# A change to a kernel

A Trainium2 kernel in raw Bass. Each change is traced through the code before it is run; then its result is given, and at the end why.

## The inputs

From the reference program:

~~~python
kernel_name = 'mk_dlrm_tower_d1_rec_r8_d7e81d'
~~~

The reference program's inputs, by name, type and shape:

~~~text
dense_ctx: float32 [512, 16]
ids: int32 [512, 32]
tbl_0: float32 [1000, 256]
tbl_1: float32 [1000, 256]
tbl_2: float32 [1250, 256]
tbl_3: float32 [12500, 256]
tbl_4: float32 [1000, 256]
tbl_5: float32 [1000, 256]
tbl_6: float32 [1000, 256]
tbl_7: float32 [1000, 256]
tbl_8: float32 [1250, 256]
tbl_9: float32 [1250, 256]
tbl_10: float32 [12500, 256]
tbl_11: float32 [1250, 256]
tbl_12: float32 [1000, 256]
tbl_13: float32 [1000, 256]
tbl_14: float32 [12500, 256]
tbl_15: float32 [12500, 256]
tbl_16: float32 [1000, 256]
tbl_17: float32 [12500, 256]
tbl_18: float32 [12500, 256]
tbl_19: float32 [1000, 256]
tbl_20: float32 [1250, 256]
tbl_21: float32 [12500, 256]
tbl_22: float32 [1250, 256]
tbl_23: float32 [12500, 256]
tbl_24: float32 [1250, 256]
tbl_25: float32 [1000, 256]
tbl_26: float32 [1000, 256]
tbl_27: float32 [1250, 256]
tbl_28: float32 [1250, 256]
tbl_29: float32 [1000, 256]
tbl_30: float32 [1250, 256]
tbl_31: float32 [1250, 256]
W_top1: float32 [512, 512]
b_top1: float32 [512]
W_top2: float32 [512, 256]
b_top2: float32 [256]
W_top3: float32 [256, 1]
~~~

## The kernel

This version passes the check below.

~~~python
from contextlib import ExitStack
import concourse.bass as bass
from concourse import mybir
F32 = mybir.dt.float32
F32R = mybir.dt.float32r
I32 = mybir.dt.int32
ALU = mybir.AluOpType
ACT = mybir.ActivationFunctionType
P = 128
QUAD = 32
def table_bases(rows):
    bases, at = [], 0
    for r in rows:
        bases.append(at)
        at += r
    return bases
def dlrm_tower(nc, ids, row_base, tables, ids_small, small_tables, small_rows, spread, dense_t, identity,
               w1_pairs, w1_dense, b1, w2, b2, w3, out):
    FPG, SMALL = P // QUAD, ids_small.shape[0]
    GROUPS, GPF = ids.shape[1], ids.shape[2]
    F = FPG * GPF + SMALL
    D = tables.shape[1]
    BATCH = ids_small.shape[1]
    JJ, H1 = w1_pairs.shape[1], w1_pairs.shape[2]
    H2 = w2.shape[1]
    ND = dense_t.shape[0]
    CHUNKS = BATCH // P
    GPC = GROUPS // CHUNKS
    KD = D // P
    N1, N2 = H1 // P, H2 // P
    VP, VC = small_rows.shape
    VE = VP // 16 * 16
    SKEW = F + 1
    HALF = F // 2
    AGAIN = HALF - 1
    K1 = F * HALF // P
    TPQ = 4
    QPG = 2
    TPC = P // FPG
    UNITS = [tuple(range(j, min(j + 2, GPF))) for j in range(0, GPF, 2)]
    UPG = len(UNITS)
    PARTS = UPG + 1
    BANKS = 3
    ROW_GROUPS = 6
    LOADS = 2
    HOT_SLOTS = 5
    LOOKUP_LAG = 3
    WARM_UP = 22
    FILLERS = 14
    BIAS_DMAS = 3
    assert D == 2 * P and F == QUAD and H1 == 4 * P and ND == HALF
    assert UPG == 4 and QUAD == QPG * TPQ * FPG
    with ExitStack() as ctx:
        def sb(name, shape, dt=F32):
            return ctx.enter_context(nc.sbuf_tensor(name, shape, dt))
        def psum(name, shape):
            return ctx.enter_context(nc.psum_tensor(name, shape, F32))
        def sem(name):
            return ctx.enter_context(nc.semaphore(name))
        ids_sb = sb("ids_sb", [P, GROUPS, GPF], I32)
        base_sb = sb("base_sb", [P, GPF])
        idx = sb("idx", [P, GROUPS, GPF], I32)
        ids_all = sb("ids_all", [P, SMALL, BATCH], I32)
        small_rows_sb = sb("small_rows_sb", [VP, VC])
        small_sb = sb("small_sb", [VP, SMALL, VC, D])
        warm = sb("warm", [P, 2 * P], F32R)
        warm_out = sb("warm_out", [P, 1])
        small_hi = sb("small_hi", [VP, HOT_SLOTS, D], F32R)
        small_lo = sb("small_lo", [VP, HOT_SLOTS, D], F32R)
        one_hot = sb("one_hot", [VP, HOT_SLOTS, BATCH], F32R)
        looked_up = sb("looked_up", [P, KD, BATCH, SMALL])
        ident = sb("ident", [P, P])
        rows = sb("rows", [P, ROW_GROUPS, GPF, D])
        hi_lo = sb("hi_lo", [P, 2, KD, 2, QUAD * F], F32R)
        hi_hi = sb("hi_hi", [P, 2, TPQ, P])
        sums = sb("sums", [P, TPC, F])
        flipped = sb("flipped", [P, F * F + AGAIN * F])
        both = sb("both", [P, CHUNKS, F * HALF])
        dense_sb = sb("dense_sb", [ND, BATCH])
        dense_turn = sb("dense_turn", [ND, CHUNKS, P])
        packed = sb("packed", [P, K1, P])
        w1_sb = sb("w1_sb", [P, K1, H1])
        b1_sb = sb("b1_sb", [P, N1])
        w2_sb = sb("w2_sb", [P, N1, H2])
        b2_sb = sb("b2_sb", [P, N2])
        w3_sb = sb("w3_sb", [P, N2])
        h1 = sb("h1", [P, N1, P])
        h2 = sb("h2", [P, N2, P])
        y = sb("y", [1, BATCH])
        turned = psum("turned", [P, BANKS, KD, 2 * P])
        gram = psum("gram", [P, 2, TPQ, 2, P])
        p1 = psum("p1", [P, N1, P])
        ids_in = sem("ids_in")
        base_in = sem("base_in")
        rows_in = sem("rows_in")
        small_ids_in = [sem(f"small_ids_in{k}") for k in range(SMALL)]
        small_in = [sem(f"small_in{n}") for n in range(SMALL * LOADS)]
        ident_in = sem("ident_in")
        small_rest_in = [sem(f"small_rest_in{k}") for k in range(SMALL)]
        dense_in = sem("dense_in")
        dense_ordered = sem("dense_ordered")
        dense_turned = sem("dense_turned")
        dense_ready = sem("dense_ready")
        weights_in = sem("weights_in")
        bias_in = sem("bias_in")
        warm_ready = sem("warm_ready")
        idx_ready = sem("idx_ready")
        small_rounded = sem("small_rounded")
        small_split = sem("small_split")
        small_used = sem("small_used")
        looked_act = sem("looked_act")
        looked_dve = sem("looked_dve")
        row_in = [[sem(f"row_in{g}_{j}") for j in range(GPF)] for g in range(ROW_GROUPS)]
        turned_ready = sem("turned_ready")
        parts_rounded = sem("parts_rounded")
        parts_split = sem("parts_split")
        quads_multiplied = sem("quads_multiplied")
        quads_copied = sem("quads_copied")
        quads_summed = sem("quads_summed")
        flip_done = sem("flip_done")
        both_ready = sem("both_ready")
        pack_done = sem("pack_done")
        packed_act = sem("packed_act")
        packed_dve = sem("packed_dve")
        p1_done = sem("p1_done")
        h1_ready = sem("h1_ready")
        h1_dve = sem("h1_dve")
        p2_done = sem("p2_done")
        h2_ready = sem("h2_ready")
        h2_dve = sem("h2_dve")
        p3_done = sem("p3_done")
        y_ready = sem("y_ready")
        out_done = sem("out_done")
        block = ctx.enter_context(nc.Block())
        def part_number(g, i):
            return g * PARTS + 1 + i
        def unit_part(g, i, which):
            part = hi_lo[:, g % 2, :, which, :].rearrange("p k (b f) -> p k b f", f=F)
            return part[:, :, :, UNITS[i][0] * FPG:(UNITS[i][-1] + 1) * FPG]
        def unit_turned(g, i):
            width = len(UNITS[i]) * P
            return turned[:, (g * UPG + i) % BANKS, :, 0:width].rearrange("p k (f b) -> p k b f", b=QUAD)
        def small_part(g, which):
            part = hi_lo[:, g % 2, :, which, :].rearrange("p k (b f) -> p k b f", f=F)
            return part[:, :, :, F - SMALL:]
        def small_rows_of(g):
            return looked_up[:, :, g * QUAD:(g + 1) * QUAD, :]
        def lookup_bank(k, kd):
            return gram[:, k % 2, kd * 2:kd * 2 + 2, :, :].rearrange("p t a b -> p (t a b)")
        def pairs(step):
            whole = flipped[:, :]
            return bass.AP(whole.tensor, whole.offset + step, [whole.ap[0], [SKEW, F - 1], [step, HALF]])
        def packed_block(c, k):
            return both[:, c, k * P:(k + 1) * P]
        def last_pack(k):
            return (p1[:, k, :], turned[:, 0, 0, (k % 2) * P:(k % 2 + 1) * P])[k // 2]
        def last_p1(n):
            return gram[:, n // 2, n % 2 * (TPQ // 2), 0, :]
        def last_p2(n):
            return turned[:, 1 + n, 0, 0:P]
        last_p3 = p1[0:1, 0, :]
        def pair_runs():
            runs = []
            for x in range(JJ):
                for lo in range(0, x + HALF + 1, JJ):
                    first, last = max(lo, x + 1), min(lo + JJ - 1, x + HALF)
                    if first > last:
                        continue
                    at = HALF * x + first - x - 1
                    straight = min((F - 1 - lo) // JJ + 1, K1)
                    runs.append((0, straight, at, (lo // JJ * QUAD + x) * JJ + first % JJ, last - first + 1))
                    if straight < K1:
                        wrapped = lo + straight * JJ - F
                        row = (wrapped // JJ * QUAD + x + straight * JJ + 1) * JJ + first % JJ
                        count = K1 - straight
                        if x + (K1 - 1) * JJ == F - 1:
                            count -= 1
                        if count:
                            runs.append((straight, count, at, row, last - first + 1))
            return runs
        w1_rows = w1_pairs.rearrange("p j n -> (p j) n")
        RUNS = pair_runs()
        W1_DMAS, WEIGHT_DMAS = len(RUNS), len(RUNS) + 2
        def ordered(x):
            return x.rearrange("p (t n) -> p n t", n=FPG)
        @block.sync
        def _(sp):
            sp.dma_start(ids_sb[:, :, :], ids).then_inc(ids_in, 16)
            for k in range(SMALL):
                sp.dma_start(ids_all[:, k, :], ids_small[k:k + 1, :].broadcast_to([P, BATCH])
                             ).then_inc(small_ids_in[k], 16)
                for n in range(LOADS):
                    pieces = slice(n * (VC // LOADS), (n + 1) * (VC // LOADS))
                    sp.dma_start(small_sb[0:VE, k, pieces, :], small_tables[k, 0:VE, pieces, :]
                                 ).then_inc(small_in[k * LOADS + n], 16)
                    if n == 0:
                        sp.dma_start(small_sb[VE:, k, :, :], small_tables[k, VE:, :, :]).then_inc(small_rest_in[k], 16)
                if k == 0:
                    sp.dma_start(dense_sb[:, :], dense_t).then_inc(dense_in, 16)
            for k0, ks, at, row, run in RUNS:
                src = w1_rows[row:row + run, :]
                sp.dma_start(w1_sb[at:at + run, k0:k0 + ks, :],
                             bass.AP(src.tensor, src.offset, [[H1, run], [(QUAD + JJ) * JJ * H1, ks], [1, H1]])
                             ).then_inc(weights_in, 16)
            sp.dma_start(w1_sb[P - ND:, K1 - 1, :], w1_dense).then_inc(weights_in, 16)
            sp.dma_start(w2_sb[:, :, :], w2.rearrange("(k p) n -> p k n", p=P)).then_inc(weights_in, 16)
            sp.dma_start(b1_sb[:, :], b1).then_inc(bias_in, 16)
            sp.dma_start(b2_sb[:, :], b2).then_inc(bias_in, 16)
            sp.dma_start(w3_sb[:, :], w3).then_inc(bias_in, 16)
            sp.wait_ge(y_ready, CHUNKS)
            sp.dma_start(out, y[:, :]).then_inc(out_done, 16)
            sp.wait_ge(out_done, 16)
        @block.gpsimd
        def _(pool):
            for g in range(GROUPS):
                if g < 2:
                    pool.wait_ge(idx_ready, g + 1)
                    nc.gpsimd.nop(nofuse=True)
                if g >= ROW_GROUPS:
                    pool.wait_ge(turned_ready, (g - ROW_GROUPS + 1) * UPG)
                    nc.gpsimd.nop(nofuse=True)
                for j in range(GPF):
                    pool.indirect_dma_start(rows[:, g % ROW_GROUPS, j, :], None, tables,
                                            bass.IndirectOffsetOnAxis(idx[:, g, j:j + 1], 0)
                                            ).then_inc(row_in[g % ROW_GROUPS][j], 16)
        @block.tensor
        def _(pe):
            def look_up(k):
                for v in range(VC):
                    piece = k * VC + v
                    pe.wait_ge(small_split, piece + 1)
                    for part, operand in enumerate((small_hi, small_lo)):
                        for kd in range(KD):
                            if v == 0 and part == 0 and k >= 2:
                                pe.wait_ge((looked_act, looked_dve)[kd], k - 1)
                            last = nc.tensor.matmul(lookup_bank(k, kd),
                                                    operand[:, piece % HOT_SLOTS, kd * P:(kd + 1) * P],
                                                    one_hot[:, piece % HOT_SLOTS, :],
                                                    start=(v == 0 and part == 0), stop=(v == VC - 1 and part == 1))
                    last.then_inc(small_used, 1)
            def turn(g, i):
                u = g * UPG + i
                if u >= BANKS:
                    before = u - BANKS
                    pe.wait_ge(parts_split, part_number(before // UPG, before % UPG) + 1)
                for n, j in enumerate(UNITS[i]):
                    pe.wait_ge(row_in[g % ROW_GROUPS][j], 16 * (g // ROW_GROUPS + 1))
                    for kd in range(KD):
                        last = nc.tensor.transpose(turned[:, u % BANKS, kd, n * P:(n + 1) * P],
                                                   rows[:, g % ROW_GROUPS, j, kd * P:(kd + 1) * P], ident[:, :])
                last.then_inc(turned_ready, 1)
            def multiply(g, q):
                if q == 0:
                    pe.wait_ge(parts_split, (g + 1) * PARTS)
                if g:
                    pe.wait_ge(quads_summed, (g - 1) * QPG + q + 1)
                for t in range(TPQ):
                    cols = slice((q * TPQ + t) * P, (q * TPQ + t + 1) * P)
                    for kd in range(KD):
                        last = nc.tensor.matmul(gram[:, q, t, :, :], hi_lo[:, g % 2, kd, 0, cols],
                                                hi_lo[:, g % 2, kd, :, cols], start=(kd == 0), stop=(kd == KD - 1))
                last.then_inc(quads_multiplied, 1)
            def pack(c):
                pe.wait_ge(both_ready, c + 1)
                pe.wait_ge(dense_ready, 1)
                if c:
                    pe.wait_ge(y_ready, c)
                for k in range(K1):
                    last = nc.tensor.transpose(p1[:, k, :], packed_block(c, k), ident[:, :])
                last.then_inc(pack_done, 1)
            def first_layer(c):
                pe.wait_ge(packed_act, c + 1)
                pe.wait_ge(weights_in, 16 * WEIGHT_DMAS)
                for n in range(N1):
                    for k in range(K1):
                        last = nc.tensor.matmul(p1[:, n, :], w1_sb[:, k, n * P:(n + 1) * P], packed[:, k, :],
                                                start=(k == 0), stop=(k == K1 - 1))
                last.then_inc(p1_done, 1)
            def second_layer(c):
                pe.wait_ge(h1_ready, c + 1)
                for n in range(N2):
                    for k in range(N1):
                        last = nc.tensor.matmul(p1[:, n, :], w2_sb[:, k, n * P:(n + 1) * P], h1[:, k, :],
                                                start=(k == 0), stop=(k == N1 - 1))
                last.then_inc(p2_done, 1)
            def third_layer(c):
                pe.wait_ge(h2_ready, c + 1)
                for k in range(N2):
                    last = nc.tensor.matmul(p1[0:1, 2, :], w3_sb[:, k:k + 1], h2[:, k, :],
                                            start=(k == 0), stop=(k == N2 - 1))
                last.then_inc(p3_done, 1)
            pe.wait_ge(warm_ready, 1)
            for _ in range(WARM_UP):
                nc.tensor.matmul(turned[:, 0, 0, :], warm[:, 0:P], warm[:, :], start=True, stop=True)
            for k in range(SMALL):
                look_up(k)
                if k == 2:
                    pe.wait_ge(ident_in, 16)
                    pe.wait_ge(dense_ordered, 1)
                    for c in range(CHUNKS):
                        last = nc.tensor.transpose(p1[:, c, 0:ND], dense_turn[:, c, :], ident[0:ND, 0:ND])
                    last.then_inc(dense_turned, 1)
            pe.wait_ge(looked_act, SMALL)
            pe.wait_ge(looked_dve, SMALL)
            for g in range(GROUPS):
                done = g // GPC - 1
                turn(g, 0)
                if g:
                    multiply(g - 1, 0)
                turn(g, 1)
                if g:
                    multiply(g - 1, 1)
                if done >= 0 and g % GPC == 1:
                    pack(done)
                turn(g, 2)
                if done >= 0 and g % GPC == 1:
                    first_layer(done)
                if done >= 0 and g % GPC == 2:
                    second_layer(done)
                turn(g, 3)
                if done >= 0 and g % GPC == 2:
                    third_layer(done)
            for q in range(QPG):
                multiply(GROUPS - 1, q)
            for _ in range(FILLERS):
                nc.tensor.matmul(turned[:, 1, 0, :], hi_lo[:, 0, 0, 0, 0:P], hi_lo[:, 0, 0, 0, 0:2 * P],
                                 start=True, stop=True)
            c = CHUNKS - 1
            pe.wait_ge(both_ready, c + 1)
            pe.wait_ge(y_ready, c)
            for k in range(K1):
                last = nc.tensor.transpose(last_pack(k), packed_block(c, k), ident[:, :])
                if k % 2:
                    last.then_inc(pack_done, 1)
            for k in range(K1):
                pe.wait_ge((packed_act, packed_dve)[k // 2], (c + 1, 1)[k // 2])
                for n in range(N1):
                    last = nc.tensor.matmul(last_p1(n), w1_sb[:, k, n * P:(n + 1) * P], packed[:, k, :],
                                            start=(k == 0), stop=(k == K1 - 1))
                    if k == K1 - 1:
                        last.then_inc(p1_done, 1)
            for k in range(N1):
                pe.wait_ge((h1_ready, h1_dve)[k % 2], (c + k // 2 + 1, k // 2 + 1)[k % 2])
                for n in range(N2):
                    last = nc.tensor.matmul(last_p2(n), w2_sb[:, k, n * P:(n + 1) * P], h1[:, k, :],
                                            start=(k == 0), stop=(k == N1 - 1))
                    if k == N1 - 1:
                        last.then_inc(p2_done, 1)
            for k in range(N2):
                pe.wait_ge((h2_ready, h2_dve)[k], (c + 1, 1)[k])
                last = nc.tensor.matmul(last_p3, w3_sb[:, k:k + 1], h2[:, k, :], start=(k == 0), stop=(k == N2 - 1))
            last.then_inc(p3_done, 1)
        @block.scalar
        def _(act):
            def copy(dst, src):
                return nc.scalar.activation(dst, src, ACT.Copy)
            def round_small_table(k):
                for v in range(VC):
                    piece = k * VC + v
                    if v % (VC // LOADS) == 0:
                        act.wait_ge(small_in[k * LOADS + v * LOADS // VC], 16)
                    if v == 0:
                        act.wait_ge(small_rest_in[k], 16)
                    if piece >= HOT_SLOTS:
                        act.wait_ge(small_used, piece - HOT_SLOTS + 1)
                    copy(small_hi[:, piece % HOT_SLOTS, :], small_sb[:, k, v, :]).then_inc(small_rounded, 1)
                    if v == LOOKUP_LAG and k:
                        copy_looked(k - 1)
                    if v == LOOKUP_LAG and k == 1:
                        act.wait_ge(dense_in, 16)
                        copy(dense_turn[:, :, :].rearrange("p c (n t) -> p c n t", n=FPG),
                             dense_sb[:, :].rearrange("p (c t n) -> p c n t", n=FPG, c=CHUNKS)).then_inc(dense_ordered, 1)
                    if v == LOOKUP_LAG + 1 and k == 3:
                        act.wait_ge(dense_turned, 1)
                        copy(both[:, :, F * HALF - ND:], p1[:, 0:CHUNKS, 0:ND]).then_inc(dense_ready, 1)
            def copy_looked(k):
                act.wait_ge(small_used, k * VC + VC)
                copy(looked_up[:, 0, :, k], lookup_bank(k, 0)).then_inc(looked_act, 1)
            def round_small(g):
                if g >= 2:
                    act.wait_ge(quads_multiplied, (g - 1) * QPG)
                copy(small_part(g, 0), small_rows_of(g)).then_inc(parts_rounded, 1)
            def round_unit(g, i):
                act.wait_ge(turned_ready, g * UPG + i + 1)
                copy(unit_part(g, i, 0), unit_turned(g, i)).then_inc(parts_rounded, 1)
            def copy_quad(g, q):
                act.wait_ge(quads_multiplied, g * QPG + q + 1)
                if g:
                    act.wait_ge(quads_summed, (g - 1) * QPG + q + 1)
                copy(hi_hi[:, q, :, :], gram[:, q, :, 0, :]).then_inc(quads_copied, 1)
            def copy_packed(c):
                act.wait_ge(pack_done, c + 1)
                if c:
                    act.wait_ge(p1_done, c)
                copy(packed[:, :, :], p1[:, :, :]).then_inc(packed_act, 1)
            def finish_h1(c):
                act.wait_ge(p1_done, c + 1)
                act.wait_ge(bias_in, 16 * BIAS_DMAS)
                if c:
                    act.wait_ge(p2_done, c)
                for n in range(N1):
                    last = nc.scalar.activation(h1[:, n, :], p1[:, n, :], ACT.Relu, bias=b1_sb[:, n:n + 1])
                last.then_inc(h1_ready, 1)
            def finish_h2(c):
                act.wait_ge(p2_done, c + 1)
                if c:
                    act.wait_ge(p3_done, c)
                for n in range(N2):
                    last = nc.scalar.activation(h2[:, n, :], p1[:, n, :], ACT.Relu, bias=b2_sb[:, n:n + 1])
                last.then_inc(h2_ready, 1)
            def finish_y(c):
                act.wait_ge(p3_done, c + 1)
                copy(ordered(y[:, c * P:(c + 1) * P]), p1[0:1, 2, :].rearrange("p (n t) -> p n t", n=FPG)
                     ).then_inc(y_ready, 1)
            act.dma_start(base_sb[:, :], row_base).then_inc(base_in, 16)
            act.dma_start(small_rows_sb[:, :], small_rows).then_inc(rows_in, 16)
            act.dma_start(ident[:, :], identity).then_inc(ident_in, 16)
            act.wait_ge(warm_ready, 1)
            copy(warm_out[:, :], warm[:, 0:1].bitcast(F32))
            for k in range(SMALL):
                round_small_table(k)
            copy_looked(SMALL - 1)
            act.wait_ge(looked_act, SMALL)
            act.wait_ge(looked_dve, SMALL)
            for g in range(GROUPS):
                done = g // GPC - 1
                round_small(g)
                round_unit(g, 0)
                if g:
                    copy_quad(g - 1, 0)
                round_unit(g, 1)
                if g:
                    copy_quad(g - 1, 1)
                if done >= 0 and g % GPC == 1:
                    copy_packed(done)
                round_unit(g, 2)
                if done >= 0 and g % GPC == 1:
                    finish_h1(done)
                if done >= 0 and g % GPC == 2:
                    finish_h2(done)
                round_unit(g, 3)
                if done >= 0 and g % GPC == 2:
                    finish_y(done)
            for q in range(QPG):
                copy_quad(GROUPS - 1, q)
            c = CHUNKS - 1
            act.wait_ge(pack_done, c + 1)
            act.wait_ge(p1_done, c)
            copy(packed[:, 0:K1 // 2, :], p1[:, 0:K1 // 2, :]).then_inc(packed_act, 1)
            act.wait_ge(p2_done, c)
            for n in range(0, N1, 2):
                act.wait_ge(p1_done, c + n + 1)
                nc.scalar.activation(h1[:, n, :], last_p1(n), ACT.Relu, bias=b1_sb[:, n:n + 1]).then_inc(h1_ready, 1)
            act.wait_ge(p2_done, c + 1)
            act.wait_ge(p3_done, c)
            nc.scalar.activation(h2[:, 0, :], last_p2(0), ACT.Relu, bias=b2_sb[:, 0:1]).then_inc(h2_ready, 1)
        @block.vector
        def _(dve):
            def split_small_table(k):
                dve.wait_ge(small_ids_in[k], 16)
                for v in range(VC):
                    piece = k * VC + v
                    if piece >= HOT_SLOTS:
                        dve.wait_ge(small_used, piece - HOT_SLOTS + 1)
                    nc.vector.tensor_scalar(one_hot[:, piece % HOT_SLOTS, :], ids_all[0:VP, k, :],
                                            small_rows_sb[:, v:v + 1], None, ALU.is_equal)
                    dve.wait_ge(small_rounded, piece + 1)
                    nc.vector.tensor_tensor(small_lo[:, piece % HOT_SLOTS, :], small_sb[:, k, v, :],
                                            small_hi[:, piece % HOT_SLOTS, :].bitcast(F32), ALU.subtract
                                            ).then_inc(small_split, 1)
                    if v == LOOKUP_LAG and k:
                        copy_looked(k - 1)
            def copy_looked(k):
                dve.wait_ge(small_used, k * VC + VC)
                nc.vector.tensor_copy(looked_up[:, 1, :, k], lookup_bank(k, 1)).then_inc(looked_dve, 1)
            def split_small(g):
                dve.wait_ge(parts_rounded, g * PARTS + 1)
                nc.vector.tensor_tensor(small_part(g, 1), small_rows_of(g), small_part(g, 0).bitcast(F32),
                                        ALU.subtract).then_inc(parts_split, 1)
            def split_unit(g, i):
                dve.wait_ge(parts_rounded, part_number(g, i) + 1)
                nc.vector.tensor_tensor(unit_part(g, i, 1), unit_turned(g, i), unit_part(g, i, 0).bitcast(F32),
                                        ALU.subtract).then_inc(parts_split, 1)
            def sum_quad(g, q):
                dve.wait_ge(quads_copied, g * QPG + q + 1)
                t0 = (g % GPC * QPG + q) * TPQ
                for n in range(FPG):
                    lanes = slice(QUAD * n, QUAD * (n + 1))
                    last = nc.vector.scalar_tensor_tensor(out=sums[lanes, t0:t0 + TPQ, :],
                                                          in0=hi_hi[lanes, q, :, lanes], scalar=0.5,
                                                          in1=gram[lanes, q, :, 1, lanes],
                                                          op0=ALU.mult, op1=ALU.add)
                last.then_inc(quads_summed, 1)
            def flip(c):
                dve.wait_ge(quads_summed, (c + 1) * GPC * QPG)
                by_field = sums[:, :, :].rearrange("p t j -> p j t")
                nc.vector.transpose(flipped[:, F * F - 1:(F + AGAIN) * F - 1].rearrange("p (j i) -> p j i", i=F),
                                    by_field[:, 0:AGAIN, :]).then_inc(flip_done, 1)
                dve.wait_ge(flip_done, 2 * c + 1)
                nc.vector.transpose(flipped[:, 0:F * F].rearrange("p (j i) -> p j i", i=F), by_field
                                    ).then_inc(flip_done, 1)
                dve.wait_ge(flip_done, 2 * c + 2)
                nc.vector.tensor_tensor(both[:, c, 0:F * HALF - ND].rearrange("p (i s) -> p i s", s=HALF),
                                        pairs(1), pairs(F), ALU.add).then_inc(both_ready, 1)
            nc.vector.memset(warm[:, :].bitcast(F32), 0.0).then_inc(warm_ready, 1)
            dve.wait_ge(ids_in, 16)
            dve.wait_ge(base_in, 16)
            nc.vector.tensor_tensor(idx[:, 0, :], ids_sb[:, 0, :], base_sb[:, :], ALU.add).then_inc(idx_ready, 1)
            nc.vector.tensor_tensor(idx[:, 1:, :], ids_sb[:, 1:, :],
                                    base_sb[:, None, :].broadcast_to([P, GROUPS - 1, GPF]), ALU.add
                                    ).then_inc(idx_ready, 1)
            dve.wait_ge(rows_in, 16)
            for k in range(SMALL):
                split_small_table(k)
            copy_looked(SMALL - 1)
            dve.wait_ge(looked_act, SMALL)
            dve.wait_ge(looked_dve, SMALL)
            for g in range(GROUPS):
                split_small(g)
                split_unit(g, 0)
                if g:
                    sum_quad(g - 1, 0)
                split_unit(g, 1)
                if g:
                    sum_quad(g - 1, 1)
                if g and g % GPC == 0:
                    flip(g // GPC - 1)
                split_unit(g, 2)
                split_unit(g, 3)
            for q in range(QPG):
                sum_quad(GROUPS - 1, q)
            c = CHUNKS - 1
            flip(c)
            dve.wait_ge(pack_done, c + 2)
            dve.wait_ge(p1_done, c)
            nc.vector.tensor_copy(packed[:, K1 // 2:, :], turned[:, 0, 0, :].rearrange("p (k b) -> p k b", b=P)
                                  ).then_inc(packed_dve, 1)
            dve.wait_ge(bias_in, 16 * BIAS_DMAS)
            dve.wait_ge(p2_done, c)
            for n in range(1, N1, 2):
                dve.wait_ge(p1_done, c + n + 1)
                nc.vector.tensor_scalar(h1[:, n, :], last_p1(n), b1_sb[:, n:n + 1], 0.0, ALU.add,
                                        ALU.max).then_inc(h1_dve, 1)
            dve.wait_ge(p2_done, c + 2)
            nc.vector.tensor_scalar(h2[:, 1, :], last_p2(1), b2_sb[:, 1:2], 0.0, ALU.add,
                                    ALU.max).then_inc(h2_dve, 1)
            dve.wait_ge(p3_done, c + 1)
            nc.vector.tensor_copy(ordered(y[:, c * P:]), last_p3.rearrange("p (n t) -> p n t", n=FPG)
                                  ).then_inc(y_ready, 1)
def kernel(**inputs):
    import numpy as np
    import concourse.bacc as bacc
    from concourse.bass_utils import run_bass_kernel_spmd
    n_small, pieces = 4, 8
    ids = np.asarray(inputs["ids"])
    batch, fields = ids.shape
    tables = [np.asarray(inputs[f"tbl_{f}"]) for f in range(fields)]
    w1, w2, w3 = (np.asarray(inputs[f"W_top{n}"]) for n in (1, 2, 3))
    n_pairs = fields * (fields - 1) // 2
    by_size = sorted(range(fields), key=lambda f: len(tables[f]))
    small = sorted(by_size[:n_small])
    gathered = [f for f in range(fields) if f not in small]
    at = np.array(gathered + small)
    v = len(tables[small[0]])
    assert all(len(tables[f]) == v for f in small) and v % pieces == 0 and v // pieces <= P
    per_gather = P // QUAD
    ids_gathered = ids[:, gathered].reshape(batch // QUAD, QUAD, -1, per_gather).transpose(3, 1, 0, 2)
    base = np.array(table_bases([len(tables[f]) for f in gathered]), np.float32)
    i, j = np.meshgrid(at, at, indexing="ij")
    a, b = np.minimum(i, j), np.maximum(i, j)
    row = np.where(i == j, n_pairs, a * fields - a * (a + 1) // 2 + b - a - 1)
    padded = np.concatenate([w1[:n_pairs], np.zeros((1, w1.shape[1]), w1.dtype)])
    order = row.reshape(fields, P // QUAD, -1).transpose(1, 0, 2).reshape(P, -1)
    arrays = {
        "ids": np.ascontiguousarray(ids_gathered.reshape(P, batch // QUAD, -1)),
        "row_base": np.repeat(base.reshape(-1, per_gather).T, QUAD, axis=0),
        "tables": np.concatenate([tables[f] for f in gathered]),
        "ids_small": np.ascontiguousarray(ids[:, small].T),
        "small_tables": np.stack([tables[f] for f in small]).reshape(n_small, v // pieces, pieces, -1),
        "small_rows": np.arange(v, dtype=np.float32).reshape(-1, pieces),
        "spread": np.repeat(np.eye(n_small, dtype=np.float32)[:, :, None], v // pieces, axis=2),
        "dense_t": np.ascontiguousarray(np.asarray(inputs["dense_ctx"]).T),
        "identity": np.eye(P, dtype=np.float32),
        "w1_pairs": padded[order],
        "w1_dense": w1[n_pairs:],
        "b1": np.ascontiguousarray(np.asarray(inputs["b_top1"]).reshape(-1, P).T),
        "w2": w2,
        "b2": np.ascontiguousarray(np.asarray(inputs["b_top2"]).reshape(-1, P).T),
        "w3": np.ascontiguousarray(w3[:, 0].reshape(-1, P).T),
    }
    nc = bacc.Bacc("TRN2", target_bir_lowering=False, num_devices=1)
    args = [nc.dram_tensor(name, a.shape, mybir.dt.from_np(a.dtype), kind="ExternalInput").ap()
            for name, a in arrays.items()]
    out = nc.dram_tensor("out", (1, batch), F32, kind="ExternalOutput").ap()
    dlrm_tower(nc, *args, out)
    result = run_bass_kernel_spmd(nc, [arrays], core_ids=[0]).results[0]["out"]
    return result.reshape(-1, 1)
~~~

## The check

Each version is built for the chip and then run in the instruction-level simulator with its race detector on. The run must end, and the outputs must be finite and agree with the reference within bounds. A version can fail by a data race, a semaphore race, a deadlock, NaN or inf, wrong values, a read of memory that it has not written, or a refusal by the build. The simulator fills memory that was never written with NaN and refuses most reads of bytes that still belong to an earlier tile.

## Change 1, to the kernel above

~~~diff
--- before.py
+++ after.py
@@ -32,21 +32,23 @@
     VE = VP // 16 * 16
     SKEW = F + 1
     HALF = F // 2
-    AGAIN = HALF - 1
     K1 = F * HALF // P
     TPQ = 4
     QPG = 2
     TPC = P // FPG
     UNITS = [tuple(range(j, min(j + 2, GPF))) for j in range(0, GPF, 2)]
     UPG = len(UNITS)
-    PARTS = UPG + 1
     BANKS = 3
+    ACT_UNITS, DVE_UNITS = (0, 2), (1, 3)
+    ACT_PARTS, DVE_PARTS = len(ACT_UNITS) + 1, len(DVE_UNITS)
+    ACT_LANES, DVE_LANES = (0, 1), (2, 3)
     ROW_GROUPS = 6
-    LOADS = 2
+    LOADS = (4, 2, 2, 2)
     HOT_SLOTS = 5
     LOOKUP_LAG = 3
-    WARM_UP = 22
-    FILLERS = 14
+    WARM_UP = 30
+    FILLERS = 16
+    FIRST_ROWS = HALF + 1
     BIAS_DMAS = 3
     assert D == 2 * P and F == QUAD and H1 == 4 * P and ND == HALF
     assert UPG == 4 and QUAD == QPG * TPQ * FPG
@@ -71,10 +73,9 @@
         looked_up = sb("looked_up", [P, KD, BATCH, SMALL])
         ident = sb("ident", [P, P])
         rows = sb("rows", [P, ROW_GROUPS, GPF, D])
-        hi_lo = sb("hi_lo", [P, 2, KD, 2, QUAD * F], F32R)
-        hi_hi = sb("hi_hi", [P, 2, TPQ, P])
-        sums = sb("sums", [P, TPC, F])
-        flipped = sb("flipped", [P, F * F + AGAIN * F])
+        e = sb("e", [P, 2, KD, QUAD * F])
+        sums = sb("sums", [P, 2, F, TPC])
+        flipped = sb("flipped", [P, F * F])
         both = sb("both", [P, CHUNKS, F * HALF])
         dense_sb = sb("dense_sb", [ND, BATCH])
         dense_turn = sb("dense_turn", [ND, CHUNKS, P])
@@ -88,13 +89,13 @@
         h2 = sb("h2", [P, N2, P])
         y = sb("y", [1, BATCH])
         turned = psum("turned", [P, BANKS, KD, 2 * P])
-        gram = psum("gram", [P, 2, TPQ, 2, P])
+        gram = psum("gram", [P, 2, QPG, TPQ, P])
         p1 = psum("p1", [P, N1, P])
         ids_in = sem("ids_in")
         base_in = sem("base_in")
         rows_in = sem("rows_in")
         small_ids_in = [sem(f"small_ids_in{k}") for k in range(SMALL)]
-        small_in = [sem(f"small_in{n}") for n in range(SMALL * LOADS)]
+        small_in = [[sem(f"small_in{k}_{n}") for n in range(LOADS[k])] for k in range(SMALL)]
         ident_in = sem("ident_in")
         small_rest_in = [sem(f"small_rest_in{k}") for k in range(SMALL)]
         dense_in = sem("dense_in")
@@ -112,11 +113,11 @@
         looked_dve = sem("looked_dve")
         row_in = [[sem(f"row_in{g}_{j}") for j in range(GPF)] for g in range(ROW_GROUPS)]
         turned_ready = sem("turned_ready")
-        parts_rounded = sem("parts_rounded")
-        parts_split = sem("parts_split")
+        parts_act = sem("parts_act")
+        parts_dve = sem("parts_dve")
         quads_multiplied = sem("quads_multiplied")
-        quads_copied = sem("quads_copied")
-        quads_summed = sem("quads_summed")
+        sums_act = sem("sums_act")
+        sums_dve = sem("sums_dve")
         flip_done = sem("flip_done")
         both_ready = sem("both_ready")
         pack_done = sem("pack_done")
@@ -132,30 +133,36 @@
         y_ready = sem("y_ready")
         out_done = sem("out_done")
         block = ctx.enter_context(nc.Block())
-        def part_number(g, i):
-            return g * PARTS + 1 + i
-        def unit_part(g, i, which):
-            part = hi_lo[:, g % 2, :, which, :].rearrange("p k (b f) -> p k b f", f=F)
+        def unit_part(g, i):
+            part = e[:, g % 2, :, :].rearrange("p k (b f) -> p k b f", f=F)
             return part[:, :, :, UNITS[i][0] * FPG:(UNITS[i][-1] + 1) * FPG]
         def unit_turned(g, i):
             width = len(UNITS[i]) * P
             return turned[:, (g * UPG + i) % BANKS, :, 0:width].rearrange("p k (f b) -> p k b f", b=QUAD)
-        def small_part(g, which):
-            part = hi_lo[:, g % 2, :, which, :].rearrange("p k (b f) -> p k b f", f=F)
-            return part[:, :, :, F - SMALL:]
+        def small_part(g):
+            return e[:, g % 2, :, :].rearrange("p k (b f) -> p k b f", f=F)[:, :, :, F - SMALL:]
         def small_rows_of(g):
             return looked_up[:, :, g * QUAD:(g + 1) * QUAD, :]
+        def diagonal(g, n, quads):
+            lanes = slice(QUAD * n, QUAD * (n + 1))
+            return gram[lanes, g % 2, quads, :, lanes].rearrange("p q t j -> p (q t) j")
+        def diagonal_sums(g, n, quads):
+            t0 = (g % GPC * QPG + quads.start) * TPQ
+            tiles = (quads.stop - quads.start) * TPQ
+            return sums[QUAD * n:QUAD * (n + 1), g // GPC % 2, :, t0:t0 + tiles].rearrange("p j t -> p t j")
         def lookup_bank(k, kd):
-            return gram[:, k % 2, kd * 2:kd * 2 + 2, :, :].rearrange("p t a b -> p (t a b)")
-        def pairs(step):
+            return gram[:, k % 2, kd, :, :].rearrange("p t b -> p (t b)")
+        def pairs(x0, x1):
             whole = flipped[:, :]
-            return bass.AP(whole.tensor, whole.offset + step, [whole.ap[0], [SKEW, F - 1], [step, HALF]])
+            return bass.AP(whole.tensor, whole.offset + SKEW * x0 + 1, [whole.ap[0], [SKEW, x1 - x0], [1, HALF]])
+        def pairs_out(c, x0, x1):
+            return both[:, c, x0 * HALF:x1 * HALF].rearrange("p (i s) -> p i s", s=HALF)
         def packed_block(c, k):
             return both[:, c, k * P:(k + 1) * P]
         def last_pack(k):
             return (p1[:, k, :], turned[:, 0, 0, (k % 2) * P:(k % 2 + 1) * P])[k // 2]
         def last_p1(n):
-            return gram[:, n // 2, n % 2 * (TPQ // 2), 0, :]
+            return gram[:, GROUPS % 2, n // 2, n % 2 * (TPQ // 2), :]
         def last_p2(n):
             return turned[:, 1 + n, 0, 0:P]
         last_p3 = p1[0:1, 0, :]
@@ -189,12 +196,11 @@
             for k in range(SMALL):
                 sp.dma_start(ids_all[:, k, :], ids_small[k:k + 1, :].broadcast_to([P, BATCH])
                              ).then_inc(small_ids_in[k], 16)
-                for n in range(LOADS):
-                    pieces = slice(n * (VC // LOADS), (n + 1) * (VC // LOADS))
+                sp.dma_start(small_sb[VE:, k, :, :], small_tables[k, VE:, :, :]).then_inc(small_rest_in[k], 16)
+                for n in range(LOADS[k]):
+                    pieces = slice(n * (VC // LOADS[k]), (n + 1) * (VC // LOADS[k]))
                     sp.dma_start(small_sb[0:VE, k, pieces, :], small_tables[k, 0:VE, pieces, :]
-                                 ).then_inc(small_in[k * LOADS + n], 16)
-                    if n == 0:
-                        sp.dma_start(small_sb[VE:, k, :, :], small_tables[k, VE:, :, :]).then_inc(small_rest_in[k], 16)
+                                 ).then_inc(small_in[k][n], 16)
                 if k == 0:
                     sp.dma_start(dense_sb[:, :], dense_t).then_inc(dense_in, 16)
             for k0, ks, at, row, run in RUNS:
@@ -241,25 +247,30 @@
             def turn(g, i):
                 u = g * UPG + i
                 if u >= BANKS:
-                    before = u - BANKS
-                    pe.wait_ge(parts_split, part_number(before // UPG, before % UPG) + 1)
+                    g0, i0 = (u - BANKS) // UPG, (u - BANKS) % UPG
+                    if i0 in ACT_UNITS:
+                        pe.wait_ge(parts_act, g0 * ACT_PARTS + ACT_UNITS.index(i0) + 2)
+                    else:
+                        pe.wait_ge(parts_dve, g0 * DVE_PARTS + DVE_UNITS.index(i0) + 1)
                 for n, j in enumerate(UNITS[i]):
                     pe.wait_ge(row_in[g % ROW_GROUPS][j], 16 * (g // ROW_GROUPS + 1))
                     for kd in range(KD):
                         last = nc.tensor.transpose(turned[:, u % BANKS, kd, n * P:(n + 1) * P],
                                                    rows[:, g % ROW_GROUPS, j, kd * P:(kd + 1) * P], ident[:, :])
                 last.then_inc(turned_ready, 1)
-            def multiply(g, q):
-                if q == 0:
-                    pe.wait_ge(parts_split, (g + 1) * PARTS)
-                if g:
-                    pe.wait_ge(quads_summed, (g - 1) * QPG + q + 1)
-                for t in range(TPQ):
-                    cols = slice((q * TPQ + t) * P, (q * TPQ + t + 1) * P)
-                    for kd in range(KD):
-                        last = nc.tensor.matmul(gram[:, q, t, :, :], hi_lo[:, g % 2, kd, 0, cols],
-                                                hi_lo[:, g % 2, kd, :, cols], start=(kd == 0), stop=(kd == KD - 1))
-                last.then_inc(quads_multiplied, 1)
+            def multiply(g):
+                pe.wait_ge(parts_act, (g + 1) * ACT_PARTS + (1 if g == GROUPS - 1 else 0))
+                pe.wait_ge(parts_dve, (g + 1) * DVE_PARTS)
+                if g >= 2:
+                    pe.wait_ge(sums_act, g - 1)
+                    pe.wait_ge(sums_dve, g - 1)
+                for q in range(QPG):
+                    for t in range(TPQ):
+                        cols = slice((q * TPQ + t) * P, (q * TPQ + t + 1) * P)
+                        for kd in range(KD):
+                            last = nc.tensor.matmul(gram[:, g % 2, q, t, :], e[:, g % 2, kd, cols],
+                                                    e[:, g % 2, kd, cols], start=(kd == 0), stop=(kd == KD - 1))
+                    last.then_inc(quads_multiplied, 1)
             def pack(c):
                 pe.wait_ge(both_ready, c + 1)
                 pe.wait_ge(dense_ready, 1)
@@ -304,31 +315,27 @@
             pe.wait_ge(looked_dve, SMALL)
             for g in range(GROUPS):
                 done = g // GPC - 1
-                turn(g, 0)
+                for i in range(BANKS):
+                    turn(g, i)
+                if done >= 0 and g % GPC == 3:
+                    third_layer(done)
                 if g:
-                    multiply(g - 1, 0)
-                turn(g, 1)
-                if g:
-                    multiply(g - 1, 1)
+                    multiply(g - 1)
                 if done >= 0 and g % GPC == 1:
                     pack(done)
-                turn(g, 2)
+                if done >= 0 and g % GPC == 2:
+                    second_layer(done)
+                turn(g, BANKS)
                 if done >= 0 and g % GPC == 1:
                     first_layer(done)
-                if done >= 0 and g % GPC == 2:
-                    second_layer(done)
-                turn(g, 3)
-                if done >= 0 and g % GPC == 2:
-                    third_layer(done)
-            for q in range(QPG):
-                multiply(GROUPS - 1, q)
+            multiply(GROUPS - 1)
             for _ in range(FILLERS):
-                nc.tensor.matmul(turned[:, 1, 0, :], hi_lo[:, 0, 0, 0, 0:P], hi_lo[:, 0, 0, 0, 0:2 * P],
-                                 start=True, stop=True)
+                nc.tensor.matmul(turned[:, 1, 0, :], warm[:, 0:P], warm[:, :], start=True, stop=True)
             c = CHUNKS - 1
-            pe.wait_ge(both_ready, c + 1)
             pe.wait_ge(y_ready, c)
             for k in range(K1):
+                if k % 2 == 0:
+                    pe.wait_ge(both_ready, c + 1 + k // 2)
                 last = nc.tensor.transpose(last_pack(k), packed_block(c, k), ident[:, :])
                 if k % 2:
                     last.then_inc(pack_done, 1)
@@ -357,8 +364,8 @@
             def round_small_table(k):
                 for v in range(VC):
                     piece = k * VC + v
-                    if v % (VC // LOADS) == 0:
-                        act.wait_ge(small_in[k * LOADS + v * LOADS // VC], 16)
+                    if v % (VC // LOADS[k]) == 0:
+                        act.wait_ge(small_in[k][v * LOADS[k] // VC], 16)
                     if v == 0:
                         act.wait_ge(small_rest_in[k], 16)
                     if piece >= HOT_SLOTS:
@@ -376,18 +383,20 @@
             def copy_looked(k):
                 act.wait_ge(small_used, k * VC + VC)
                 copy(looked_up[:, 0, :, k], lookup_bank(k, 0)).then_inc(looked_act, 1)
-            def round_small(g):
+            def copy_small(g):
                 if g >= 2:
                     act.wait_ge(quads_multiplied, (g - 1) * QPG)
-                copy(small_part(g, 0), small_rows_of(g)).then_inc(parts_rounded, 1)
-            def round_unit(g, i):
+                copy(small_part(g), small_rows_of(g)).then_inc(parts_act, 1)
+            def copy_unit(g, i):
                 act.wait_ge(turned_ready, g * UPG + i + 1)
-                copy(unit_part(g, i, 0), unit_turned(g, i)).then_inc(parts_rounded, 1)
-            def copy_quad(g, q):
-                act.wait_ge(quads_multiplied, g * QPG + q + 1)
-                if g:
-                    act.wait_ge(quads_summed, (g - 1) * QPG + q + 1)
-                copy(hi_hi[:, q, :, :], gram[:, q, :, 0, :]).then_inc(quads_copied, 1)
+                copy(unit_part(g, i), unit_turned(g, i)).then_inc(parts_act, 1)
+            def copy_diagonals(g, quads):
+                act.wait_ge(quads_multiplied, g * QPG + quads.stop)
+                if g // GPC >= 2:
+                    act.wait_ge(flip_done, g // GPC - 1)
+                for n in ACT_LANES:
+                    last = copy(diagonal_sums(g, n, quads), diagonal(g, n, quads))
+                last.then_inc(sums_act, 1)
             def copy_packed(c):
                 act.wait_ge(pack_done, c + 1)
                 if c:
@@ -424,25 +433,23 @@
             act.wait_ge(looked_dve, SMALL)
             for g in range(GROUPS):
                 done = g // GPC - 1
-                round_small(g)
-                round_unit(g, 0)
+                copy_small(g)
+                for i in ACT_UNITS:
+                    copy_unit(g, i)
+                if done >= 0 and g % GPC == 3:
+                    finish_y(done)
                 if g:
-                    copy_quad(g - 1, 0)
-                round_unit(g, 1)
-                if g:
-                    copy_quad(g - 1, 1)
+                    copy_diagonals(g - 1, slice(0, QPG))
                 if done >= 0 and g % GPC == 1:
                     copy_packed(done)
-                round_unit(g, 2)
-                if done >= 0 and g % GPC == 1:
                     finish_h1(done)
                 if done >= 0 and g % GPC == 2:
                     finish_h2(done)
-                round_unit(g, 3)
-                if done >= 0 and g % GPC == 2:
-                    finish_y(done)
+            g, i = GROUPS - 1, UPG - 1
+            act.wait_ge(turned_ready, g * UPG + i + 1)
+            copy(unit_part(g, i)[:, 0, :, :], unit_turned(g, i)[:, 0, :, :]).then_inc(parts_act, 1)
             for q in range(QPG):
-                copy_quad(GROUPS - 1, q)
+                copy_diagonals(g, slice(q, q + 1))
             c = CHUNKS - 1
             act.wait_ge(pack_done, c + 1)
             act.wait_ge(p1_done, c)
@@ -473,35 +480,26 @@
             def copy_looked(k):
                 dve.wait_ge(small_used, k * VC + VC)
                 nc.vector.tensor_copy(looked_up[:, 1, :, k], lookup_bank(k, 1)).then_inc(looked_dve, 1)
-            def split_small(g):
-                dve.wait_ge(parts_rounded, g * PARTS + 1)
-                nc.vector.tensor_tensor(small_part(g, 1), small_rows_of(g), small_part(g, 0).bitcast(F32),
-                                        ALU.subtract).then_inc(parts_split, 1)
-            def split_unit(g, i):
-                dve.wait_ge(parts_rounded, part_number(g, i) + 1)
-                nc.vector.tensor_tensor(unit_part(g, i, 1), unit_turned(g, i), unit_part(g, i, 0).bitcast(F32),
-                                        ALU.subtract).then_inc(parts_split, 1)
-            def sum_quad(g, q):
-                dve.wait_ge(quads_copied, g * QPG + q + 1)
-                t0 = (g % GPC * QPG + q) * TPQ
-                for n in range(FPG):
-                    lanes = slice(QUAD * n, QUAD * (n + 1))
-                    last = nc.vector.scalar_tensor_tensor(out=sums[lanes, t0:t0 + TPQ, :],
-                                                          in0=hi_hi[lanes, q, :, lanes], scalar=0.5,
-                                                          in1=gram[lanes, q, :, 1, lanes],
-                                                          op0=ALU.mult, op1=ALU.add)
-                last.then_inc(quads_summed, 1)
-            def flip(c):
-                dve.wait_ge(quads_summed, (c + 1) * GPC * QPG)
-                by_field = sums[:, :, :].rearrange("p t j -> p j t")
-                nc.vector.transpose(flipped[:, F * F - 1:(F + AGAIN) * F - 1].rearrange("p (j i) -> p j i", i=F),
-                                    by_field[:, 0:AGAIN, :]).then_inc(flip_done, 1)
-                dve.wait_ge(flip_done, 2 * c + 1)
-                nc.vector.transpose(flipped[:, 0:F * F].rearrange("p (j i) -> p j i", i=F), by_field
-                                    ).then_inc(flip_done, 1)
-                dve.wait_ge(flip_done, 2 * c + 2)
-                nc.vector.tensor_tensor(both[:, c, 0:F * HALF - ND].rearrange("p (i s) -> p i s", s=HALF),
-                                        pairs(1), pairs(F), ALU.add).then_inc(both_ready, 1)
+            def copy_unit(g, i):
+                if g >= 2:
+                    dve.wait_ge(quads_multiplied, (g - 1) * QPG)
+                dve.wait_ge(turned_ready, g * UPG + i + 1)
+                nc.vector.tensor_copy(unit_part(g, i), unit_turned(g, i)).then_inc(parts_dve, 1)
+            def copy_diagonals(g, quads):
+                dve.wait_ge(quads_multiplied, g * QPG + quads.stop)
+                if g // GPC >= 2:
+                    dve.wait_ge(flip_done, g // GPC - 1)
+                for n in DVE_LANES:
+                    last = nc.vector.tensor_copy(diagonal_sums(g, n, quads), diagonal(g, n, quads))
+                last.then_inc(sums_dve, 1)
+            def flip(c, j0, j1):
+                last_group = 1 if c == CHUNKS - 1 else 0
+                dve.wait_ge(sums_act, (c + 1) * GPC + last_group)
+                dve.wait_ge(sums_dve, (c + 1) * GPC + last_group)
+                if c:
+                    dve.wait_ge(both_ready, c)
+                nc.vector.transpose(flipped[:, j0 * F:j1 * F].rearrange("p (j i) -> p j i", i=F),
+                                    sums[:, c % 2, j0:j1, :]).then_inc(flip_done, 1)
             nc.vector.memset(warm[:, :].bitcast(F32), 0.0).then_inc(warm_ready, 1)
             dve.wait_ge(ids_in, 16)
             dve.wait_ge(base_in, 16)
@@ -516,21 +514,28 @@
             dve.wait_ge(looked_act, SMALL)
             dve.wait_ge(looked_dve, SMALL)
             for g in range(GROUPS):
-                split_small(g)
-                split_unit(g, 0)
+                copy_unit(g, DVE_UNITS[0])
                 if g:
-                    sum_quad(g - 1, 0)
-                split_unit(g, 1)
-                if g:
-                    sum_quad(g - 1, 1)
+                    copy_diagonals(g - 1, slice(0, QPG))
+                if g < GROUPS - 1:
+                    copy_unit(g, DVE_UNITS[1])
                 if g and g % GPC == 0:
-                    flip(g // GPC - 1)
-                split_unit(g, 2)
-                split_unit(g, 3)
+                    c = g // GPC - 1
+                    flip(c, 0, F)
+                    dve.wait_ge(flip_done, c + 1)
+                    nc.vector.tensor_copy(pairs_out(c, 0, F - 1), pairs(0, F - 1)).then_inc(both_ready, 1)
+            g, i = GROUPS - 1, UPG - 1
+            dve.wait_ge(turned_ready, g * UPG + i + 1)
+            nc.vector.tensor_copy(unit_part(g, i)[:, 1, :, :], unit_turned(g, i)[:, 1, :, :]).then_inc(parts_dve, 1)
             for q in range(QPG):
-                sum_quad(GROUPS - 1, q)
+                copy_diagonals(g, slice(q, q + 1))
             c = CHUNKS - 1
-            flip(c)
+            flip(c, 0, FIRST_ROWS)
+            dve.wait_ge(flip_done, c + 1)
+            nc.vector.tensor_copy(pairs_out(c, 0, HALF), pairs(0, HALF)).then_inc(both_ready, 1)
+            flip(c, FIRST_ROWS, F)
+            dve.wait_ge(flip_done, c + 2)
+            nc.vector.tensor_copy(pairs_out(c, HALF, F - 1), pairs(HALF, F - 1)).then_inc(both_ready, 1)
             dve.wait_ge(pack_done, c + 2)
             dve.wait_ge(p1_done, c)
             nc.vector.tensor_copy(packed[:, K1 // 2:, :], turned[:, 0, 0, :].rearrange("p (k b) -> p k b", b=P)
~~~

### Trace

1. The diff, in order.
- Constants: `AGAIN` and `PARTS` go. `ACT_UNITS`/`DVE_UNITS`, the lane splits, `LOADS = (4, 2, 2, 2)`, `FIRST_ROWS`, and new warm-up and filler counts come in.
- SBUF: `hi_lo` and `hi_hi` become F32 `e`; `sums` is double buffered; `flipped` shrinks.
- PSUM: `gram` becomes `[P, 2, QPG, TPQ, P]`.
- Semaphores: `parts_act`/`parts_dve` and `sums_act`/`sums_dve` replace four others. `small_in` is nested.
- Helpers: `unit_part`, `small_part`, `diagonal`, `diagonal_sums`, `lookup_bank`, `pairs`, `pairs_out` and `last_p1` change.
- Sync: the small loads are reordered.
- PE: `turn` waits, `multiply`, loop order, fillers on `warm`, split final pack.
- ACT and DVE: plain copies, diagonal copies, a split of the last unit, `flip` in pieces.

2. Sizes. F = 32, SMALL = 4 and FPG = 4 give GPF = 7, UPG = 4, GPC = 4, TPC = 32, K1 = 4. The lookup bank is 512 floats wide, matching BATCH = 512, so CHUNKS = 4 and GROUPS = 16. PSUM: `turned` takes 3 banks, `gram` 2·2·4·128·4 = 8192 B (4 banks), `p1` one. The total is eight, as before. SBUF shrinks.

3. Do the small loads still meet their waits? For k=0, VC // 4 = 2, so v = 0,2,4,6 wait on indices 0..3. For the others v = 0,4 wait on 0,1. The remainder rows keep `small_rest_in[k]`. Each load has its own semaphore. `lookup_bank(k, kd)` is bank 2(k%2)+kd, one whole bank as before. Closed.

4. Can `turn` overwrite an unread bank? u=3 reuses unit (0,0), waiting `parts_act` ≥ 2, which is small plus unit 0. u=4 reuses (0,1): `parts_dve` ≥ 1. u=5 reuses (0,2): `parts_act` ≥ 3. u=6 reuses (0,3): `parts_dve` ≥ 2. At u=63 the old unit is (15,0): `parts_act` ≥ 45+2 = 47, reached after that copy. These counts each come from one strict FIFO engine, so they name the right copy.

5. Does the main loop deadlock? `multiply(g-1)` runs in PE trip g after three turns. It needs `parts_act` ≥ 3g and `parts_dve` ≥ 2g, all from trip g-1. DVE's second unit in trip g-1 follows `copy_diagonals(g-2)`, whose multiply runs before PE's fourth turn. In trip 3, `third_layer(done)` requires done ≥ 0, so it starts at g=7; its `h2_ready` comes from ACT trip 6. `finish_y` follows ACT's units 0 and 2, already turned. At the end `parts_act` reaches 48+1 = 49 and `parts_dve` reaches 31+1 = 32, both equal to the last multiply's waits. No cycle.

6. Reuse of `e`: ACT waits `quads_multiplied` ≥ 2(g-1) in `copy_small`, and DVE has the same wait in `copy_unit`; for g=2 that is 2, meaning group 0 finished. Reuse of `gram`: `multiply(2)` waits both sums semaphores ≥ 1. The diagonal copies of ACT use quadrants 0 and 1 and those of DVE use 2 and 3, so a shared bank is read in different quadrants, which the Trainium skill's PSUM page allows.

7. `sums` and `flipped`. Group 8 waits `flip_done` ≥ 1 before reusing half 0. Final sums counts are 15+2 = 17, as the last flip asks. First flip writes columns 0..543; `pairs(0,16)` reads up to 33·15+16 = 511. The second flip writes 544..1023, so it does not touch that read. `pairs(16,31)` reads 529..1006, after `flip_done` ≥ 5. `both_ready` reaches 3+2 = 5, matching k=2's wait of 5. The first two packed blocks need columns 0..255 of `both`, just x = 0..15. The full gram is symmetric, so dropping the second summand is sound.

8. The last unit, u=63, sits in `turned` bank 0, where KD·2P·4 = 2048 B is one bank. ACT reads `unit_turned(g, i)[:, 0, :, :]` and DVE reads `[:, 1, :, :]`, on all 128 partitions. Both wait only `turned_ready` ≥ 64. Is anything ordering the two reads? No line does. The PSUM page counts ACT and DVE reads of one bank and quadrant as a collision, even at disjoint columns. DVE may arrive later after other work, but that is not an order. This is an open fault.

9. Where does `last_p1` now land? `gram[:, GROUPS % 2, n // 2, n % 2 * (TPQ // 2), :]`: index 0, then n=0 → bank 0 offset 0, n=1 → bank 0 offset 2·128·4 = 1024 B, n=2 → bank 1 offset 0, n=3 → bank 1 offset 1024 B. In the earlier layout the same step was 2·256·4 = 2048 B, a bank of its own for each n.

10. Run the final first layer, k outer and n inner. k=0,n=0 starts and sets its bits. k=0,n=1 starts and clears the written bits of the whole bank across all quadrants. k=1,n=0 has `start=False` and finds clear bits, so it overwrites k=0's partial sum. n=2 suffers the same under n=3. Groups 1 and 3 keep their sums, since later matmuls do not clear. Half of `h1` for the last 128 samples loses its k=0 term.

11. The same banks with readers: at k=3, n=0 increments `p1_done` to c+1, and ACT immediately may run `nc.scalar.activation(h1[:, n, :], last_p1(n)...)` on bank 0. PE goes on with k=3,n=1, writing bank 0. Then DVE reads `last_p1(1)` in bank 0 after c+2, with no ordering against ACT's read of `last_p1(0)`. ACT waits only c+1 there. All partitions are involved, so PE-write against ACT-read is an unordered access to one bank and quadrant. It recurs for n=2 and n=3.

12. Remaining places. Fillers write `turned` bank 1, whose reader (15,1) is covered by `parts_dve` ≥ 32. `warm` is zeroed and F32R. `last_p2` and `last_p3` keep their own banks.

13. Weighing: the accumulation loss in step 10 holds on every schedule. The bank conflicts of steps 8 and 11 lack any order and arise while the kernel runs, before outputs are compared. With the race detector on, the conflict is expected to be reported first. Wrong values are the close alternative if only overlapping bytes count.

Verdict before the run: it fails with a data race (chance of passing: 5 in 100).

### Result

The version failed with a data race.

~~~text
PsumBankConflict: PSUM bank conflict (core 0): Activation READ(turned) and the earlier DVE READ(turned) both use PSUM bank 0, partitions 0-31, and nothing orders them: the earlier instruction is DVE instruction #139 and engine Activation is only synchronized with DVE instructions through #135.
Prior Instruction I-2177 : DVE TensorCopy wait:S[turned_ready]>=64 out=[dt.float32@e_set+3096:[[4096, 128], [32, 32], [1, 4]]] in=[dt.float32@turned_set+256:[[1536, 128], [1, 32], [32, 4]]]  update:S[parts_dve]++1
Current Instruction I-1853 : ACT Activation wait:S[turned_ready]>=64 out=[dt.float32@e_set+2072:[[4096, 128], [32, 32], [1, 4]]] in=[dt.float32@turned_set:[[1536, 128], [1, 32], [32, 4]], 0, 1, 0] func=ActivationFunctionType.Copy  update:S[parts_act]++1
~~~

## Trying a fix

Step 8 found this: I-2177 (DVE, `turned_set+256`, kd 1) and I-1853 (Activation, offset 0) both read `turned` bank 0 after only `turned_ready>=64`; DVE needs a wait on ACT's last `parts_act`. Steps 9 to 11 show shared `last_p1` banks, mended too.

~~~diff
--- before.py
+++ after.py
@@ -163,5 +163,5 @@
             return (p1[:, k, :], turned[:, 0, 0, (k % 2) * P:(k % 2 + 1) * P])[k // 2]
         def last_p1(n):
-            return gram[:, GROUPS % 2, n // 2, n % 2 * (TPQ // 2), :]
+            return gram[:, n // 2, n % 2, 0, :]
         def last_p2(n):
             return turned[:, 1 + n, 0, 0:P]
@@ -527,4 +527,5 @@
             g, i = GROUPS - 1, UPG - 1
             dve.wait_ge(turned_ready, g * UPG + i + 1)
+            dve.wait_ge(parts_act, GROUPS * ACT_PARTS + 1)
             nc.vector.tensor_copy(unit_part(g, i)[:, 1, :, :], unit_turned(g, i)[:, 1, :, :]).then_inc(parts_dve, 1)
             for q in range(QPG):
~~~

`parts_act` reaches 48 + 1 = 49 only when ACT's half copy is complete, and nothing ACT does before it waits for DVE's half, so no cycle arises. `last_p1` now gives each n one of the four `gram` banks; both halves are free because `both_ready` 5 follows all 17 counts of `sums_act` and `sums_dve`. The remaining risk is another unordered access that the stop at `turned` hid. Chance of passing: 90 in 100.

The patched version passed the check.

The run confirms that the patched version passes, though not on a chip. The wait for `parts_act` ≥ 49 cures the conflict with one edge between the two half reads. It gives up only their overlap: ACT and DVE still take one half each. The `last_p1` hunk mends the layout of steps 9 to 11. No run tested either hunk alone, so the need for the `last_p1` hunk rests on the code.

## Why change 1 failed

The deciding rule is in the message and the Trainium skill's PSUM page: two engines may not use one bank and quadrant unordered, even for reads of disjoint columns. The first kernel read each unit from both engines too, but `split_unit` waited on `parts_rounded`, which ACT's copy raised.

A run on a chip could go wrong too: the PSUM page measured ScalarE reads against VectorE reads of one bank and quadrant raising `PSUM_COLLISION` in 20 of 20 executes with overlapping streams, mostly with wrong data. This kernel on a chip: not run.

The trace in hindsight. The forecast of a data race was right, and step 8 decided it.

The result settles that read against read at disjoint columns counts here. Steps 9 to 11 named a second fault in `last_p1`. By the code and the PSUM page it stands, but the simulator stopped earlier, and no version with that layout ran to the end. The patched version lacks it, since `gram[:, n // 2, n % 2, 0, :]` gives each n its own bank. Step 13's order between the wrong values and the bank conflicts is borne out for step 8's pair only.

To carry over. When a PSUM evacuation is split between ScalarE and VectorE, work out the bank and quadrants of each half. Where the halves share a bank and quadrant, look for a chain of waits that orders one engine's access after the other's, directly or through a third engine; a shared wait on the producer does not order two readers.
